# A change to a kernel

A Trainium2 kernel in Tile. Each change is traced through the code before it is run; then its result is given, and at the end why.

## The inputs

From the reference program:

~~~python
kernel_name = 'mk_seq_preln_d4_jaxref_r8_6b16f7'
~~~

The reference program's inputs, by name, type and shape:

~~~text
L0_attn_x: float32 [8, 512, 128]
L0_attn_Wq: float32 [128, 128]
L0_attn_Wk: float32 [128, 64]
L0_attn_Wv: float32 [128, 64]
L0_attn_memory: float32 [64, 64]
L0_attn_memory_norm: float32 [64]
L0_attn_memory_weight: float32 [1]
L0_ffn_gate_v: float32 [8, 128]
L0_ffn_gate_g: float32 [8]
L0_ffn_gate_b: float32 [8]
L0_ffn_w1_v: float32 [8, 512, 128]
L0_ffn_w1_g: float32 [8, 512]
L0_ffn_b1: float32 [8, 512]
L0_ffn_w2_v: float32 [8, 128, 512]
L0_ffn_w2_g: float32 [8, 128]
L0_ffn_b2: float32 [8, 128]
L1_attn_qK: float32 [128, 128]
L1_attn_qV: float32 [128, 128]
L1_attn_kK: float32 [128, 128]
L1_attn_kV: float32 [128, 128]
L1_attn_vK: float32 [128, 128]
L1_attn_vV: float32 [128, 128]
L1_attn_pK: float32 [128, 128]
L1_attn_pV: float32 [128, 128]
L1_attn_fK: float32 [512, 128]
L1_attn_fV: float32 [512, 128]
L1_ffn_Wg: float32 [128, 6]
L1_ffn_bg: float32 [6]
L1_ffn_W1: float32 [6, 128, 256]
L1_ffn_b1: float32 [6, 256]
L1_ffn_W2: float32 [6, 256, 128]
L1_ffn_b2: float32 [6, 128]
L2_attn_fw_in_w: float32 [512, 128]
L2_attn_fw_conv_w: float32 [256, 1, 4]
L2_attn_fw_conv_b: float32 [256]
L2_attn_fw_xproj_w: float32 [40, 256]
L2_attn_fw_dt_w: float32 [256, 8]
L2_attn_fw_dt_b: float32 [256]
L2_attn_fw_Alog: float32 [256, 16]
L2_attn_fw_Dp: float32 [256]
L2_attn_fw_out_w: float32 [128, 256]
L2_attn_bw_in_w: float32 [512, 128]
L2_attn_bw_conv_w: float32 [256, 1, 4]
L2_attn_bw_conv_b: float32 [256]
L2_attn_bw_xproj_w: float32 [40, 256]
L2_attn_bw_dt_w: float32 [256, 8]
L2_attn_bw_dt_b: float32 [256]
L2_attn_bw_Alog: float32 [256, 16]
L2_attn_bw_Dp: float32 [256]
L2_attn_bw_out_w: float32 [128, 256]
L2_attn_proj_w: float32 [128, 256]
L2_attn_proj_b: float32 [128]
L2_attn_ln_w: float32 [128]
L2_attn_ln_b: float32 [128]
L2_ffn_gate_W: float32 [128, 8]
L2_ffn_W1: float32 [8, 128, 64]
L2_ffn_b1: float32 [8, 64]
L2_ffn_W2: float32 [8, 64, 128]
L2_ffn_b2: float32 [8, 128]
L2_ffn_Ws1: float32 [128, 64]
L2_ffn_bs1: float32 [64]
L2_ffn_Ws2: float32 [64, 128]
L2_ffn_bs2: float32 [128]
L2_ffn_route_scale: float32 []
L3_attn_Wq: float32 [128, 128]
L3_attn_Wk: float32 [128, 128]
L3_attn_Wv: float32 [128, 128]
L3_ffn_gate_w: float32 [16, 128]
L3_ffn_expert_bias: float32 [16]
L3_ffn_w_gate: float32 [16, 128, 128]
L3_ffn_w_up: float32 [16, 128, 128]
L3_ffn_w_down: float32 [16, 128, 128]
L3_ffn_shared_gate_w: float32 [128, 128]
L3_ffn_shared_up_w: float32 [128, 128]
L3_ffn_shared_down_w: float32 [128, 128]
~~~

## The kernel

This version passes the check below. Parts that the changes do not touch are left out, as marked.

~~~python
from contextlib import ExitStack, nullcontext
import concourse.bass as bass
import concourse.tile as tile
from concourse import mybir
from concourse._compat import with_exitstack
from concourse.masks import make_identity
F32 = mybir.dt.float32
F32R = mybir.dt.float32r
BF16 = mybir.dt.bfloat16
I32 = mybir.dt.int32
AF = mybir.ActivationFunctionType
ALU = mybir.AluOpType
# ... lines 13 to 18 stand in the diff
NI = 4
D = 128
# ... lines 21 to 33 stand in the diff
        self.vp = ctx.enter_context(tc.tile_pool(name="small", bufs=2))
        self.tp = ctx.enter_context(tc.tile_pool(name="wide", bufs=NT))
        self.x = self.cp.tile([P, NB, NI, D], F32, name="xres")
        self.ident = self.cp.tile([P, P], F32, name="ident")
        make_identity(nc, self.ident)
        self.mhalf = self.cp.tile([P, 16], F32, name="mhalf")
        nc.gpsimd.memset(self.mhalf, -0.5)
        self.col = self.cp.tile(list(I["cols"].shape), F32, name="cols")
        nc.sync.dma_start(self.col, I["cols"])
        nb = I["rows"].shape[0]
        self.row = self.cp.tile([P, nb], F32, name="rows")
        nc.sync.dma_start(self.row, I["rows"].rearrange("(o n) -> o n", o=1).broadcast_to([P, nb]))
        self.cache = {}
    def at(self, t, f):
        self.todo.append((t, len(self.todo), f))
    def span(self, t0, t1, fs):
        for n, f in enumerate(fs):
            self.at(t0 + (t1 - t0) * (n + 0.5) / len(fs), f)
# ... lines 52 to 55 left out
    def nm(self, name):
        self.n += 1
        return f"{name}_{self.n}"
    def T(self, name, dtype=F32):
        return self.tp.tile([P, 512], dtype, tag="T", name=self.nm(name), bufs=NT)
    def V(self, name, shape, dtype=F32, bufs=2):
        return self.vp.tile(list(shape), dtype, tag=name, name=self.nm(name), bufs=bufs)
# ... lines 63 to 69 stand in the diff
        return self.ps("b", name)
    def pm(self, name):
        return self.ps("m", name)
    def cols(self, name, n=None):
        a, b = COLS[name]
        return self.col[:, a:b]
# ... lines 76 to 89 stand in the diff
        ap = ap if sl is None else ap[:, sl]
        w = ap.shape[-1]
# ... lines 92 to 96 left out
    def wsplit(self, w, name):
        hi, lo = self.T(name + "h", F32R), self.T(name + "l", F32R)
        self.nc.gpsimd.tensor_copy(hi, w)
        self.nc.gpsimd.tensor_tensor(lo, w, hi.bitcast(F32), ALU.subtract)
# ... lines 101 to 107 stand in the diff
        nc = self.nc
        st = self.V("lnst", [P, NI, 6])
        mv = self.V("lnmv", [P, NI, 2])
        rs = self.V("lnrs", [P, NI])
        for i in range(NI):
            nc.vector.bn_stats(st[:, i, :], src[:, i, :])
            nc.vector.bn_aggr(mv[:, i, :], st[:, i, :])
# ... lines 115 to 120 left out
    def trp(self, h, name):
        p = self.pm(name)
        for i in range(NI):
            self.tr(p[:, i * P : (i + 1) * P], h[:, i * P : (i + 1) * P])
        return p
# ... lines 126 to 132 stand in the diff
            self.cache[key] = f()
        return self.cache[key]
def blk(t, i, w=P):
    return t[:, i * w : (i + 1) * w]
def v3(t, n):
    return t.rearrange("p (i d) -> p i d", i=n)
# ... lines 139 to 156 left out
            nc.gpsimd.memset(t[:, :, 8:9], 1.0)
class AttnUnit:
# ... lines 159 to 165 stand in the diff
        def q():
            self.msp = k.msp[hg % 2]
            self.qs, self.ks = self.ops()
            p = k.pm("qstk")
# ... lines 170 to 182 stand in the diff
        return [q, kk]
    def stage_max(self):
        k, nc = self.k, self.k.nc
        st = []
        def score(i, gs):
            n = P * (i + 1) if self.causal else S
            def f():
                ps = self.pS("s")
                for o, g in enumerate(gs):
                    k.mm(ps[:, o * n : (o + 1) * n], blk(self.rq, i), self.rk[g][:, :n])
                mx = blk(self.msp, i).rearrange("p (g c) -> p g c", c=32)[:, gs[0] : gs[-1] + 1, 24]
                if self.causal:
                    for o, g in enumerate(gs):
                        junk = k.V("junk", [P, S], BF16)
                        nc.vector.tensor_tensor_reduce(
                            junk[:, :n], ps[:, o * n : (o + 1) * n], k.maskS[:, S - n :], 1.0, -3.0e38, ALU.add, ALU.max, mx[:, o : o + 1]
                        )
                else:
                    nc.vector.tensor_reduce(mx, ps[:, : len(gs) * n].rearrange("p (g t) -> p g t", t=n), AX.X, ALU.max)
# ... lines 202 to 212 left out
    def stage_prob(self):
        k, nc = self.k, self.k.nc
        st = []
        def prob(js, g):
            def f():
                ps = self.pT("t")
                pt = k.T("pt")
                o = 0
                for j in js:
                    c0 = j * P if self.causal else 0
                    n = S - c0
                    k.mm(ps[:, o : o + n], blk(self.rk[g], j), self.rq2[:, c0:], stop=not self.causal)
                    if self.causal:
# ... lines 226 to 232 stand in the diff
                if js[0] == 0:
                    self.po = k.pm("po")
                for j in js:
                    c0 = j * P if self.causal else 0
                    for g in range(4):
# ... lines 238 to 244 stand in the diff
        for js in jss:
            for g in (2, 3, 0, 1):
                st.append(prob(js, g))
            if prev is not None:
                st.append(av(prev))
            prev = js
        st.append(av(prev))
        return st
# ... lines 253 to 260 left out
def attn_layer(k, t, U, batches, prep, units_of, post):
    at = lambda t0, t1, fs: k.span(t + U * t0, t + U * t1, fs)
    for b in range(batches):
# ... lines 264 to 267 left out
        for hg, un in enumerate(units):
            u = 4 * b + hg
            at(u - 0.6, u - 0.5, un.stage_stack())
            mx = un.stage_max()
# ... lines 272 to 274 left out
        at(4 * b + 5.4, 4 * b + 7, post(b, units))
    return lambda b: t + U * (4 * b + 7)
def l0a(k, t, batches, U=15.0):
    nc = k.nc
    d0 = {}
    def setup():
        k.once("attn", lambda: attn_consts(k))
        w = k.load("l0_w")
# ... lines 283 to 289 stand in the diff
        d0["w"], d0["1-w"] = w1, w1m
    k.at(t - 4 * U, setup)
    st8 = {}
    def prep(b):
        x = k.x[:, b]
        d = st8[b] = {}
        def f0():
            d["hT"] = k.transposed(k.ln(x, "h"), "hT")
        def f1():
            p = k.pm("pq")
            k.mm(p, d0["wq"], d["hT"])
            d["q"] = k.split(p, "q")
            t, e, a, sg = k.T("et"), k.T("ee"), k.T("ea"), k.T("sg")
# ... lines 303 to 310 stand in the diff
            nc.gpsimd.tensor_scalar(a, a, -0.5, 2.0, ALU.mult, ALU.add)
            nc.gpsimd.tensor_tensor(e, e, a, ALU.mult)
            nc.gpsimd.tensor_tensor(e, e, t, ALU.mult)
            nc.gpsimd.tensor_tensor(sg, sg, e, ALU.add)
        def f2():
# ... lines 316 to 322 stand in the diff
            p = k.pm("pv")
            for i in range(NI):
                k.mm(blk(p, i, 64), blk(d["hT"], i), d0["wv"])
            for i in range(NI):
                nc.vector.tensor_copy(k.vx[b % 2][i][:, :8, :8], blk(p, i, 64).rearrange("p (h d) -> p h d", h=8))
        def f4():
            pn, pn3 = k.pm("pn"), k.pm("pn")
# ... lines 330 to 349 left out
        def f(i):
            def g():
                p, rr = attn_out(k, units, i)
                nc.vector.tensor_scalar(rr, rr, d0["1-w"], None, ALU.mult)
                t = k.V("t", [P, 16, 8])
                nc.vector.tensor_tensor(t, p[:, :, :8], rr.unsqueeze(2).broadcast_to([P, 16, 8]), ALU.mult)
                nc.gpsimd.tensor_tensor(x[:, i], x[:, i], t.rearrange("p h d -> p (h d)"), ALU.add)
            return g
# ... lines 358 to 364 left out
def topk_mask(k, sc, E, K, out=None):
    nc = k.nc
    mx = k.V(f"mx{K}", [P, NI, 8])
# ... lines 368 to 380 left out
def l0f(k, t, batches, done, Q=8.0, setup_at=0.0):
    nc, tc = k.nc, k.tc
    d0 = {"last": []}
    groups = [list(range(g, min(g + NG, batches))) for g in range(0, batches, NG)]
    def setup0():
        d0["w1"] = k.vp.tile([P, 8 * 512], F32, tag="big", name="l0f_w1", bufs=2)
        d0["w2"] = k.vp.tile([P, 8 * 512], F32, tag="big", name="l0f_w2", bufs=2)
# ... lines 388 to 415 left out
    def wscale(ss, g, out):
        n = ss.shape[1]
        nc.gpsimd.tensor_tensor(ss, ss, k.cols("half")[:, :n], ALU.pow)
# ... lines 419 to 421 left out
    def setup1(e):
        def f():
# ... lines 424 to 435 stand in the diff
        nc.vector.tensor_copy(d0["sb"][:, :, 0:4], d0["ss1"].rearrange("p (e c) -> p e c", c=4))
        nc.vector.tensor_copy(d0["sb"][:, :, 4:8], k.cols("b1").rearrange("p (e c) -> p e c", c=4))
        wscale(d0["ss2"], k.cols("g2T"), d0["ss2"])
    def setup4(e):
        def f():
# ... lines 441 to 447 stand in the diff
    def gate(g, b):
        x = k.x[:, b]
        d = d0[b] = {}
        def f():
# ... lines 452 to 456 left out
            hT = k.transposed(d["h"], "hT")
            pg = k.pm("pg")
            for i in range(NI):
                k.mm(pg[:, i * 8 : i * 8 + 8], blk(hT, i), d0["gw"])
            lg = k.V("lg", [P, NI, 8])
            nc.vector.tensor_tensor(lg, v3(pg[:, :32], NI), k.rows("gb").unsqueeze(1).broadcast_to([P, NI, 8]), ALU.add)
# ... lines 463 to 469 stand in the diff
            j = b - groups[g][0]
            topk_mask(k, lg, 8, 2, out=d0["mk", g].rearrange("p e i -> p i e")[:, NI * j : NI * (j + 1), :])
# ... lines 472 to 500 left out
            nc.vector.tensor_copy(d0["slot", g], sl)
# ... lines 502 to 511 left out
        def f():
            j = b - groups[g][0]
            for i in range(NI):
                for c in range(2):
                    o = nc.gpsimd.indirect_dma_start(
                        out=d0["hs", g],
                        out_offset=bass.IndirectOffsetOnAxis(ap=d0["slot", g][:, NI * j + i, c : c + 1], axis=0),
                        in_=blk(d0[b]["h"], i),
                        in_offset=None,
                    )
                    for q in d0["sc", g]:
                        tc.declare_no_dep(o.ins, q.ins.name, reason="two tokens' rows differ")
                    d0["sc", g].append(o)
        return f
    def quad(g, q):
        d = {}
        def f0():
# ... lines 529 to 533 left out
        def f2(j):
            def f():
# ... lines 536 to 544 left out
                w1, sb = k.T("w1t"), k.V("sbt", [P, 8])
                nc.vector.tensor_copy(w1, d0["w1"][:, bass.ds(ev * 512, 512)])
                nc.vector.tensor_copy(sb, d0["sb"].rearrange("p e c -> p (e c)")[:, bass.ds(ev * 8, 8)])
# ... lines 548 to 554 stand in the diff
                last.append((v.ins, m.ins))
            return f
        def f3():
            nc.sync.dma_start(d0["ys", g][q * 512 : (q + 1) * 512].rearrange("(j p) d -> p j d", p=P), v3(d["ys"], 4))
        return f0, [f1] + [f2(j) for j in range(4)] + [f3]
    def combine(g, b):
        x = k.x[:, b]
        def f():
            j = b - groups[g][0]
            for c in range(2):
                y = k.T("yg")
                for i in range(NI):
                    nc.gpsimd.indirect_dma_start(
                        out=blk(y, i),
                        out_offset=None,
                        in_=d0["ys", g],
                        in_offset=bass.IndirectOffsetOnAxis(ap=d0["slot", g][:, NI * j + i, c : c + 1], axis=0),
                    )
                nc.vector.tensor_tensor(x, x, v3(y, NI), ALU.add)
# ... lines 574 to 591 left out
def softmax_rows(k, ps, nset, width):
    nc = k.nc
    sc = 128 ** -0.5
    mx = k.V(f"smx{nset}", [P, nset])
    sm = k.V(f"ssm{nset}", [P, nset])
    v = ps.rearrange("p (k n) -> p k n", n=width)
    nc.vector.tensor_reduce(mx, v, AX.X, ALU.max)
    nc.vector.tensor_scalar(mx, mx, -sc, None, ALU.mult)
# ... lines 600 to 606 stand in the diff
    nc = k.nc
    d0 = {}
# ... lines 609 to 617 left out
    def prep(b):
        x = k.x[:, b]
        d = st8[b] = {}
        def f0():
# ... lines 622 to 624 left out
        def f1(i):
            def f():
                ps = k.pm("ps")
                k.mm(ps[:, :384], blk(d["hT"], i), d0["k3"])
                pr, sm = softmax_rows(k, ps[:, :384], 3, P)
                pn = k.T("pn")
                nc.gpsimd.tensor_tensor(v3(pn[:, :384], 3), v3(pr[:, :384], 3), sm.unsqueeze(2).broadcast_to([P, 3, P]), ALU.mult)
                d["pr"].append(pn)
            return f
        def pT(q):
            p = k.pm("pp")
# ... lines 636 to 642 stand in the diff
                t = pT(q)
                p = k.pm("c")
                k.mm(p, d0[w], t)
                d[key] = k.split(p, key)
            return f
        def f3():
            t = pT(2)
            p = k.pm("v")
# ... lines 651 to 659 left out
    def post(b, units):
        x = k.x[:, b]
        d = {}
        def g0(i):
            def f():
                if i == 0:
                    d["o"] = k.T("o")
                p, rr = attn_out(k, units, i)
                nc.vector.tensor_tensor(
                    blk(d["o"], i).rearrange("p (h d) -> p h d", h=16), p[:, :, :8], rr.unsqueeze(2).broadcast_to([P, 16, 8]), ALU.mult
                )
            return f
        def g1():
            oT = k.transposed(d["o"], "oT")
            ps = k.pm("pso")
# ... lines 675 to 677 left out
        def g2():
            pr, sm = d["p"]
# ... lines 680 to 687 left out
        def g3(i):
            def f():
                xin = v3(st8[b]["xin"], NI)
                ps = k.pm("pf")
                k.mm(ps, blk(d["h2T"], i), d0["fk"])
                pr, sm = softmax_rows(k, ps, 1, S)
                fT = k.transposed(pr, "fT")
                pf = k.pm("pfo")
                for c in range(4):
                    k.mm(pf[:, :D], blk(fT, c), blk(d0["fv"], c), start=(c == 0), stop=(c == 3))
                nc.vector.scalar_tensor_tensor(xin[:, i], pf[:, :D], sm, xin[:, i], ALU.mult, ALU.add)
                nc.gpsimd.tensor_tensor(x[:, i], x[:, i], xin[:, i], ALU.add)
# ... lines 700 to 702 left out
def l1f_setup(k, t):
    d0 = {}
    def f():
        d0["w1"] = [k.wsplit(w, "w1") for w in k.load_all("l1f_w1")]
        d0["w2"] = k.load_all("l1f_w2")
        d0["s"] = k.load("l1f_s")
    k.at(t, f)
    return d0
def l1f(k, b, d0):
    nc = k.nc
    x = k.x[:, b]
    d = {}
# ... lines 715 to 721 stand in the diff
        pg = k.pm("pg")
        for i in range(NI):
            k.mm(pg[:, i * 6 : i * 6 + 6], blk(hT, i), d0["s"][:, 0:6])
        lg = k.V("lg", [P, NI, 8])
        nc.vector.memset(lg[:, :, 6:], -2.9e38)
        nc.vector.tensor_tensor(lg[:, :, :6], v3(pg[:, :24], NI), k.rows("bg").unsqueeze(1).broadcast_to([P, NI, 6]), ALU.add)
# ... lines 728 to 734 stand in the diff
        nc.vector.reciprocal(sm, sm)
        nc.vector.tensor_tensor(cb, cb, sm.unsqueeze(2).broadcast_to([P, NI, 8]), ALU.mult)
    def f2():
        p = k.pm("cTp")
# ... lines 739 to 745 stand in the diff
        nc.vector.tensor_tensor(x, x, v3(pb, NI), ALU.add)
    def f3(e):
        def f():
            hh = []
            for c in range(2):
                ph = k.pa("ph")
                n = 2 * e + c
# ... lines 753 to 759 stand in the diff
                    n = 2 * e + c
                    k.mm(blk(py, i), blk(hh[c], i), blk(d0["w2"][n // 4], n % 4), start=(c == 0), stop=(c == 1))
            for i in range(NI):
                nc.vector.scalar_tensor_tensor(x[:, i], blk(py, i), d["cb"][:, i, e : e + 1], x[:, i], ALU.mult, ALU.add)
        return f
    return [f0, f1, f2], [f3(e) for e in range(6)]
def l2a_setup(k, t):
    nc = k.nc
    d0 = {}
    def f0():
# ... lines 770 to 777 left out
        for dr in range(2):
            for tt in range(2):
                cw = k.T("cw")
                nc.sync.dma_start(cw, k.I["l2_cw"][dr, tt].rearrange("(o n) -> o n", o=1).broadcast_to([P, 512]))
                wi = w[0][:, dr * 256 : (dr + 1) * 256]
                nc.gpsimd.tensor_tensor(cw.rearrange("p (t c) -> p t c", t=2), cw.rearrange("p (t c) -> p t c", t=2), wi.unsqueeze(1).broadcast_to([P, 2, 256]), ALU.mult)
# ... lines 784 to 790 stand in the diff
            nc.vector.tensor_scalar(blk(dg, q), k.ident, k.cols("dp")[:, q : q + 1], None, ALU.mult)
        w = k.load_all("l2_wo")
        p = k.pm("wf")
# ... lines 794 to 800 stand in the diff
    k.at(t + 10, f1)
    return d0
# ... lines 803 to 816 stand in the diff
    x = k.x[:, b]
    d = {}
# ... lines 819 to 852 stand in the diff
            pd = k.pm("pd")
# ... lines 854 to 862 stand in the diff
    def delta(dr, hf):
        def f():
            pt = k.pm("pt")
            k.mm(pt, blk(d0["dt"], 2 * dr + hf), d["xd", dr])
            q = 2 * dr + hf
            r = d["dl", dr, hf] = softplus(k, pt, k.cols("db")[:, q : q + 1])
            du = d["du", dr, hf] = k.T("du")
            nc.gpsimd.tensor_tensor(du, r, d["u", dr, hf], ALU.mult)
        return f
    def state(dr, n):
        def f():
            if n == 0:
                d["y", dr] = yv = [k.pa("y") for _ in range(2)]
                for hf in range(2):
                    for i in range(NI):
                        o = (i % 2) * 256 + hf * P
                        k.mm(yv[i // 2][:, o : o + P], blk(d["u", dr, hf], i), blk(d0["dg"], 2 * dr + hf), start=(hf == 0 and i % 2 == 0), stop=False)
# ... lines 880 to 894 stand in the diff
                nc.vector.tensor_tensor_scan(rv(h), rv(da), rv(db), 0.0, ALU.mult, ALU.add)
                hc = k.T("hc")
                nc.gpsimd.tensor_tensor(hc, h, cs, ALU.mult)
                last = n == 15 and hf == 1
                for i in range(NI):
                    o = (i % 2) * 256 + hf * P
                    k.tr(yv[i // 2][:, o : o + P], blk(hc, i), start=False, stop=last and i % 2 == 1)
        return f
    def gated(dr):
        def f():
            yz = []
            for q in range(2):
                yz.append(k.T("yz"))
                nc.vector.tensor_tensor(yz[q], d["y", dr][q], d["z", dr, q], ALU.mult)
            for hf in range(2):
                p = k.pm("yTp")
# ... lines 911 to 917 stand in the diff
        for i in range(NI):
            for dr in range(2):
                for hf in range(2):
                    k.mm(blk(po, i), blk(d["yT", dr, hf], i), blk(d0["wf"], 2 * dr + hf), start=(dr + hf == 0), stop=False)
            k.mm(blk(po, i), blk(d["hT"], i), d0["ph"], start=False)
        o = k.T("o")
        nc.vector.tensor_tensor(v3(o, NI), v3(po, NI), k.rows("pb").unsqueeze(1).broadcast_to([P, NI, D]), ALU.add)
        hn = v3(k.ln(v3(o, NI), "hn"), NI)
# ... lines 926 to 934 stand in the diff
    def f():
        w = k.load_all("l2f_w")
        d0["w1"] = k.wsplit(w[0], "w1")
        d0["w2"] = w[1]
        d0["ws1"] = [t[:, :P] for t in k.wsplit(w[2], "ws1")]
        d0["ws2"], d0["b2"], d0["wg"] = blk(w[2], 1), blk(w[2], 2), w[2][:, 384:392]
        d0["es"] = k.load("c_es", dtype=F32R)
        d0["cb"] = [k.T("cb") for _ in range(2)]
        for t in d0["cb"]:
            nc.gpsimd.memset(t, 0.0)
            nc.gpsimd.memset(v3(t, NI)[:, :, 8:9], 1.0)
            nc.gpsimd.memset(v3(t, NI)[:, :, 24:25], 1.0)
    k.at(t, f)
    return d0
def l2f(k, b, d0):
    nc = k.nc
    x = k.x[:, b]
    d = {}
# ... lines 953 to 966 stand in the diff
        nc.vector.tensor_tensor(mk, sc, mk, ALU.mult)
        sm = k.V("sm", [P, NI])
        nc.vector.tensor_reduce(sm, mk, AX.X, ALU.add)
        nc.vector.reciprocal(sm, sm)
        for o in (0, 16):
            nc.vector.tensor_tensor(cb[:, :, o : o + 8], mk, sm.unsqueeze(2).broadcast_to([P, NI, 8]), ALU.mult)
# ... lines 973 to 979 stand in the diff
        def f():
            ph = k.pa("ph")
# ... lines 982 to 994 stand in the diff
        for i in range(NI):
            for c in range(5):
                k.mm(blk(py, i), blk(d["hh", c], i), blk(d0["w2"], c) if c < 4 else d0["ws2"], start=(c == 0), stop=False)
            k.mm(blk(py, i), blk(d["cT"].bitcast(F32), i), d0["b2"], start=False)
        nc.vector.tensor_tensor(x, x, v3(py, NI), ALU.add)
    return [f0, f1, f2] + [f3(c) for c in range(5)] + [f4]
def l3a(k, t, batches, done, R=5.0):
    assert batches == NB
    nc = k.nc
    d0, d = {}, {}
# ... lines 1005 to 1009 left out
    k.at(min(done(0), t) - 20, setup)
    def prep(b):
        def f():
            hT = k.transposed(k.ln(k.x[:, b], "h"), "hT")
# ... lines 1014 to 1020 stand in the diff
            d["k", b] = k.T("k")
            nc.vector.tensor_copy(d["k", b], pk)
            pv = k.pm("pv")
# ... lines 1024 to 1030 stand in the diff
        def f():
            ps = [k.pa("ps") if n % 2 else k.pb("ps") for q in range(2)]
            for b in range(NB):
                k.mm(blk(ps[b // 4], b % 4), blk(d["k", b], j), blk(d["q", b], i))
            pv = [v3(t, 4) for t in ps]
            m2 = k.V("m2", [P, 2, P])
            for q in range(2):
                nc.vector.tensor_reduce(m2[:, q], pv[q].rearrange("p b s -> p s b"), AX.X, ALU.max)
            nc.vector.tensor_tensor(m2[:, 0], m2[:, 0], m2[:, 1], ALU.max)
            a = [k.T("att") for q in range(2)]
            av = [v3(t, 4) for t in a]
# ... lines 1042 to 1048 stand in the diff
            for q in range(2):
                nc.gpsimd.tensor_tensor(av[q], av[q], sm[:, 0].unsqueeze(1).broadcast_to([P, 4, P]), ALU.mult)
# ... lines 1051 to 1054 left out
    def outs(b):
        def f():
            po = k.pm("po")
            for i in range(NI):
                for j in range(NI):
                    l = blk(d["a", i, j][b // 4], b % 4) if j <= i else d0["c"]
                    k.mm(blk(po, i), l, blk(d["v", b], j), start=(j == 0), stop=(j == NI - 1))
            nc.vector.tensor_tensor(k.x[:, b], k.x[:, b], v3(po, NI), ALU.add)
# ... lines 1063 to 1070 left out
def l3f_setup(k, t):
    d0 = {}
    def load(key, n):
        def f():
            w = k.load("l3f_" + key, slice(n * 512, (n + 1) * 512))
            d0.setdefault(key, []).append(w if key == "wd" else k.wsplit(w, key))
        return f
    def f0():
        d0["gw"] = k.load("l3f_gw")[:, :16]
    k.at(t, f0)
    k.span(t, t + 60, [load(key, n) for n in range(5) for key in ("wg", "wu", "wd")])
    return d0
def l3f(k, b, d0):
    nc = k.nc
    x = k.x[:, b]
    d = {}
# ... lines 1087 to 1100 stand in the diff
        nc.vector.tensor_tensor(cb, sc, mk, ALU.mult)
        sm = k.V("sm", [P, NI])
        nc.vector.tensor_reduce(sm, cb, AX.X, ALU.add)
        nc.vector.reciprocal(sm, sm)
        nc.vector.tensor_scalar(sm, sm, 2.826, None, ALU.mult)
        nc.vector.tensor_tensor(cb, cb, sm.unsqueeze(2).broadcast_to([P, NI, 16]), ALU.mult)
    def f2(e):
        def f():
            p1, p2 = k.pa("p1"), k.pb("p2")
# ... lines 1110 to 1116 stand in the diff
                k.mm(blk(py, i), blk(hh, i), blk(d0["wd"][e // 4], e % 4))
            if e < 16:
                for i in range(NI):
                    nc.vector.scalar_tensor_tensor(x[:, i], blk(py, i), d["cb"][:, i, e : e + 1], x[:, i], ALU.mult, ALU.add)
            else:
                nc.vector.tensor_tensor(x, x, v3(py, NI), ALU.add)
        return f
    return [f0, f1], [f2(e) for e in range(17)]
# ... lines 1125 to 1127 left out
    return l0f(k, t, batches, done, setup_at=done(0) - 95)
def run_l1a(k, t, batches, done):
    return l1a(k, t, batches)
def run_l1f(k, t, batches, done, R=22.0):
    d0 = l1f_setup(k, t - 60)
    tb = [max(t + R * b, done(b) + 12) for b in range(batches)]
    for b in range(batches):
        pre, ex = l1f(k, b, d0)
# ... lines 1136 to 1155 stand in the diff
    tb = [max(t + R * b, done(b) + 12) for b in range(batches)]
    for b in range(batches):
        k.span(tb[b] - 10, tb[b] + R, l2f(k, b, d0))
    return lambda b: tb[b] + R
def run_l3a(k, t, batches, done):
    return l3a(k, t, batches, done)
def run_l3f(k, t, batches, done, R=40.0):
    d0 = l3f_setup(k, t - 80)
    tb = [max(t + R * b, done(b) + 10) for b in range(batches)]
    for b in range(batches):
        pre, ex = l3f(k, b, d0)
# ... lines 1167 to 1169 left out
LAYERS = {"l0a": run_l0a, "l0f": run_l0f, "l1a": run_l1a, "l1f": run_l1f, "l2a": run_l2a, "l2f": run_l2f, "l3a": run_l3a, "l3f": run_l3f}
@with_exitstack
def tile_layers(ctx: ExitStack, tc: tile.TileContext, I: dict, out: bass.AP, layers=tuple(LAYERS), batches=NB):
# ... lines 1173 to 1177 left out
    done = lambda b: 0.0
    t = 0.0
    for name in layers:
        done = LAYERS[name](k, t, batches, done)
# ... lines 1182 to 1197 left out
def layouts(inp):
# ... lines 1199 to 1228 left out
    st = np.zeros((128, 32, 128), f)
# ... lines 1230 to 1244 left out
    cols = {
# ... lines 1246 to 1268 left out
    rows = {
# ... lines 1270 to 1285 left out
    w1, w2 = g("L0_ffn_w1_v"), g("L0_ffn_w2_v")
# ... lines 1287 to 1301 left out
    for dr in ("fw", "bw"):
        xp = M(dr, "xproj_w")
        st = np.zeros((256, 128), f)
# ... lines 1305 to 1347 left out
~~~

## The check

Each version is built for the chip and then run in the instruction-level simulator with its race detector on. The run must end, and the outputs must be finite and agree with the reference within bounds. A version can fail by a data race, a semaphore race, a deadlock, NaN or inf, wrong values, a read of memory that it has not written, or a refusal by the build. The simulator fills memory that was never written with NaN and refuses most reads of bytes that still belong to an earlier tile. Tile gives a tile its slot at its first write; tiles of one tag take their slots in the order in which the code first writes them, while other ready work may be reordered; a deadlock over slots is found when the kernel is built. The race detector takes semaphore waits and drains, with what follows from them, as order. Queue order serves between TensorE's matmuls and transposes, except in the row-tile case below; on another engine it does not order a compute instruction's write after an earlier compute instruction's read, whatever the distance. It also counts as data races, when nothing orders them, two engines on one PSUM bank and 32-partition quadrant, reads included; two matmuls from different row tiles of one tiling mode into one bank and quadrant; and two Pool instructions in which different Q7 cores both read or both write the same 16 partitions, the cores being counted from each operand's start partition. A wait on an engine's compute instruction covers its earlier compute instructions. Most reads of SBUF or PSUM bytes last written under another tensor's name are refused, padding included.

## Change 1, to the kernel above

~~~diff
--- before.py
+++ after.py
@@ -13,6 +13,7 @@
 AX = mybir.AxisListType
 PSUM = bass.MemoryType.PSUM
 DRAM = bass.MemoryType.DRAM
+ORDER = mybir.DependencyInfo(mybir.DependencyClass.NoSync, mybir.DependencyReason.DATA)
 P = 128
 NB = 8
 S = 512
@@ -21,13 +22,15 @@
 NEG = -1.0e30
 EPS = 1e-5
 NT = 61
-PB = {"a": 3, "b": 2, "m": 3}
+PB = {"a": 2, "b": 3, "m": 3}
 class Kern:
     def __init__(self, ctx, tc, I):
         self.tc, self.nc, self.I = tc, tc.nc, I
         nc = self.nc
         self.todo = []
         self.n = 0
+        self.fresh, self.first = {}, {}
+        self.pin = False
         self.cp = ctx.enter_context(tc.tile_pool(name="const", bufs=1))
         self.psum = ctx.enter_context(tc.tile_pool(name="psum", bufs=1, space=PSUM))
         self.dram = ctx.enter_context(tc.tile_pool(name="dram", bufs=1, space=DRAM))
@@ -63,7 +66,9 @@
     def C(self, name, shape, dtype=F32):
         return self.cp.tile(list(shape), dtype, tag=name, name=self.nm(name), bufs=1)
     def ps(self, tag, name):
-        return self.psum.tile([P, 512], F32, tag=tag, name=self.nm(name), bufs=PB[tag])
+        t = self.psum.tile([P, 512], F32, tag=tag, name=self.nm(name), bufs=PB[tag])
+        self.fresh[t.tensor.name] = tag
+        return t
     def pa(self, name):
         return self.ps("a", name)
     def pb(self, name):
@@ -76,14 +81,35 @@
     def rows(self, name):
         a, b = ROWS[name]
         return self.row[:, a:b]
+    def act(self, *a, **kw):
+        i = self.nc.scalar.activation(*a, **kw)
+        if self.pin:
+            self.tc.keep_in_program_order(i)
+    def copy(self, out, in_):
+        i = self.nc.scalar.copy(out, in_)
+        if self.pin:
+            self.tc.keep_in_program_order(i)
+    def table(self, name):
+        i = self.nc.scalar.preload_act_table_set(name)
+        if self.pin:
+            self.tc.keep_in_program_order(i)
+    def pinned(self, on):
+        self.pin = on
     def mm(self, out, lhsT, rhs, start=True, stop=True):
-        return self.nc.tensor.matmul(out, lhsT=lhsT, rhs=rhs, start=start, stop=stop)
+        return self.ordered(out, self.nc.tensor.matmul(out, lhsT=lhsT, rhs=rhs, start=start, stop=stop))
+    def ordered(self, out, i):
+        tag = self.fresh.pop(out.tensor.name, None)
+        if tag is not None and self.pin:
+            if tag in self.first:
+                self.tc.add_manual_dep(i.ins, self.first[tag], ORDER, reason="order of PSUM tiles")
+            self.first[tag] = i.ins.name
+        return i
     def mm3(self, out, w, x, start=True, stop=True):
         self.mm(out, w[0], x[0], start, False)
         self.mm(out, w[0], x[1], False, False)
         self.mm(out, w[1], x[0], False, stop)
     def tr(self, out, in_, start=True, stop=True):
-        self.nc.tensor.matmul(out, lhsT=in_, rhs=self.ident, is_transpose=True, start=start, stop=stop)
+        self.ordered(out, self.nc.tensor.matmul(out, lhsT=in_, rhs=self.ident, is_transpose=True, start=start, stop=stop))
     def load(self, name, sl=None, dtype=F32):
         t = self.T(name, dtype)
         ap = self.I[name]
@@ -101,7 +127,7 @@
         return hi, lo
     def split(self, p, name):
         hi, lo = self.T(name + "h", F32R), self.T(name + "l", F32R)
-        self.nc.scalar.copy(hi, p)
+        self.copy(hi, p)
         self.nc.vector.tensor_tensor(lo, p, hi.bitcast(F32), ALU.subtract)
         return hi, lo
     def ln(self, src, name):
@@ -126,7 +152,7 @@
     def transposed(self, h, name):
         p = self.trp(h, name)
         o = self.T(name)
-        self.nc.scalar.copy(o, p)
+        self.copy(o, p)
         return o
     def once(self, key, f):
         if key not in self.cache:
@@ -159,7 +185,7 @@
     def __init__(self, k, hg, ops, vx, kvof, causal, scale):
         self.k, self.hg, self.causal, self.scale = k, hg, causal, scale
         self.ops, self.vx, self.kvof = ops, vx, kvof
-        self.pS, self.pT = (k.pb, k.pa) if causal else (k.pa, k.pb)
+        self.pS, self.pT = (k.pa, k.pb) if causal else (k.pb, k.pa)
         self.pts = {}
     def stage_stack(self):
         k, nc, hg = self.k, self.k.nc, self.hg
@@ -170,13 +196,13 @@
             for n, (sel, t) in enumerate(self.qs):
                 k.mm(p, sel[:, hg, :], t, start=(n == 0), stop=(n == len(self.qs) - 1))
             self.rq = k.T("rq", F32R)
-            nc.scalar.copy(self.rq, p)
+            k.copy(self.rq, p)
         def kk():
             p = k.pm("kstk")
             for n, (sel, t) in enumerate(self.ks):
                 k.mm(p, sel[:, hg, :], t, start=(n == 0), stop=(n == len(self.ks) - 1))
             rk = k.T("rk")
-            nc.scalar.activation(rk.bitcast(F32R), p, AF.Identity, bias=k.cols("kone"))
+            k.act(rk.bitcast(F32R), p, AF.Identity, bias=k.cols("kone"))
             self.rk = [k.T("rk4", F32R) for g in range(4)]
             for g in range(4):
                 nc.gpsimd.tensor_scalar(self.rk[g], rk, k.cols("gmask")[:, g : g + 1], 0.0, ALU.mult, ALU.add)
@@ -226,7 +252,7 @@
                         k.mm(ps[:, o : o + P], k.identb, k.maskTb, start=False)
                     self.pts[j, g] = pt[:, o : o + n]
                     o += n
-                nc.scalar.activation(pt[:, :o], ps[:, :o], AF.Exp, scale=self.scale)
+                k.act(pt[:, :o], ps[:, :o], AF.Exp, scale=self.scale)
             return f
         def av(js):
             def f():
@@ -238,7 +264,7 @@
                         k.mm(self.po[32 * g : 32 * g + 32, c0:], self.vx[j][:, self.kvof(4 * self.hg + g), :], self.pts[j, g], start=(j == 0), stop=(j == NI - 1))
                 if js[-1] == NI - 1:
                     self.ot = k.T("ot")
-                    nc.scalar.copy(self.ot, self.po)
+                    k.copy(self.ot, self.po)
             return f
         jss = ((0,), (1,), (2, 3)) if self.causal else ((0,), (1,), (2,), (3,))
         prev = None
@@ -283,7 +309,7 @@
         d0["wq"], d0["wk2"], d0["wv"], d0["mem"] = w[:, :128], w[:, 128:256], w[:, 256:320], w[:, 320:450]
         w1 = k.C("l0_w1", [P, 1])
         w1m = k.C("l0_w1m", [P, 1])
-        nc.scalar.activation(w1, k.rows("mw"), AF.Exp, scale=-1.0)
+        k.act(w1, k.rows("mw"), AF.Exp, scale=-1.0)
         nc.vector.tensor_scalar(w1, w1, 1.0, None, ALU.add)
         nc.vector.reciprocal(w1, w1)
         nc.vector.tensor_scalar(w1m, w1, -1.0, 1.0, ALU.mult, ALU.add)
@@ -303,8 +329,8 @@
             d["sg"] = sg
             nc.vector.tensor_scalar(t, p, 0.0, None, ALU.min)
             nc.vector.tensor_scalar(sg, p, 0.0, None, ALU.max)
-            nc.scalar.activation(e, t, AF.Exp)
-            nc.scalar.activation(t, t, AF.Tanh, scale=0.5)
+            k.act(e, t, AF.Exp)
+            k.act(t, t, AF.Tanh, scale=0.5)
             nc.gpsimd.tensor_scalar(e, e, 1.0, 1.0, ALU.mult, ALU.add)
             nc.gpsimd.tensor_scalar(a, t, -1.0, 1.0, ALU.mult, ALU.add)
             nc.gpsimd.tensor_tensor(a, a, e, ALU.mult)
@@ -316,7 +342,7 @@
             p = k.pm("pk")
             k.mm(p, d0["wk2"], d["hT"])
             hi = k.T("khi", F32R)
-            nc.scalar.copy(hi, p)
+            k.copy(hi, p)
             d["k"] = k.T("kst", F32R)
             nc.vector.scalar_tensor_tensor(d["k"], hi.bitcast(F32), k.cols("lomask"), p, ALU.mult, ALU.add)
         def f3():
@@ -424,12 +450,12 @@
             w = k.load("l0f_w1n", slice(e * 512, (e + 1) * 512))
             j = k.T("junk")
             for c in range(4):
-                nc.scalar.activation(blk(j, c), blk(w, c), AF.Square, accum_out=d0["ss1"][:, 4 * e + c : 4 * e + c + 1])
+                k.act(blk(j, c), blk(w, c), AF.Square, accum_out=d0["ss1"][:, 4 * e + c : 4 * e + c + 1])
         return f
     def setup2(e):
         def f():
             w = d0["w2n", e] = k.load("l0f_w2n", slice(e * 512, (e + 1) * 512))
-            nc.scalar.activation(k.T("junk"), w, AF.Square, accum_out=d0["ss2"][:, e : e + 1])
+            k.act(k.T("junk"), w, AF.Square, accum_out=d0["ss2"][:, e : e + 1])
         return f
     def setup3():
         wscale(d0["ss1"], k.cols("g1"), d0["ss1"])
@@ -441,7 +467,7 @@
             w = d0["w2n", e]
             nc.vector.tensor_scalar(w, w, d0["ss2"][:, e : e + 1], None, ALU.mult)
             p = k.trp(w, "w2T")
-            nc.scalar.copy(d0["w2"][:, e * 512 : (e + 1) * 512], p)
+            k.copy(d0["w2"][:, e * 512 : (e + 1) * 512], p)
         return f
     k.at(setup_at, setup0)
     k.span(setup_at + 1, setup_at + 100, [f(e) for e in range(8) for f in (setup1, setup2)] + [setup3] + [setup4(e) for e in range(8)])
@@ -463,7 +489,7 @@
             mxl = k.V("mxl", [P, NI])
             nc.vector.tensor_reduce(mxl, lg, AX.X, ALU.max)
             nc.vector.tensor_tensor(lg, lg, mxl.unsqueeze(2).broadcast_to([P, NI, 8]), ALU.subtract)
-            nc.scalar.activation(lg, lg, AF.Exp)
+            k.act(lg, lg, AF.Exp)
             nc.vector.tensor_reduce(mxl, lg, AX.X, ALU.add)
             nc.vector.reciprocal(mxl, mxl)
             nc.vector.tensor_tensor(lg, lg, mxl.unsqueeze(2).broadcast_to([P, NI, 8]), ALU.mult)
@@ -548,7 +574,7 @@
                 ph, hh = k.pa("ph"), k.T("hh")
                 for c in range(4):
                     k.mm(blk(ph, c), blk(w1, c), blk(d["xT"], j))
-                    nc.scalar.activation(blk(hh, c), blk(ph, c), AF.Silu, bias=sb[:, 4 + c : 5 + c], scale=sb[:, c : c + 1])
+                    k.act(blk(hh, c), blk(ph, c), AF.Silu, bias=sb[:, 4 + c : 5 + c], scale=sb[:, c : c + 1])
                 for c in range(4):
                     m = k.mm(blk(d["py"], j), blk(hh, c), d0["w2"][:, bass.ds(ep * 512 + c * P, P)], start=(c == 0), stop=(c == 3))
                 v = nc.vector.tensor_tensor(blk(d["ys"], j), blk(d["py"], j), d0["b2"][:, bass.ds(ev * P, P)], ALU.add)
@@ -600,7 +626,7 @@
     pr = k.T("spr")
     pv = pr[:, : nset * width].rearrange("p (k n) -> p k n", n=width)
     for q in range(nset):
-        nc.scalar.activation(pv[:, q, :], v[:, q, :], AF.Exp, bias=mx[:, q : q + 1], scale=sc, accum_out=sm[:, q : q + 1])
+        k.act(pv[:, q, :], v[:, q, :], AF.Exp, bias=mx[:, q : q + 1], scale=sc, accum_out=sm[:, q : q + 1])
     nc.vector.reciprocal(sm, sm)
     return pr, sm
 def l1a(k, t, batches, U=20.0):
@@ -636,7 +662,7 @@
             for i in range(NI):
                 k.tr(blk(p, i), blk(d["pr"][i], q))
             t = k.T("pT")
-            nc.scalar.copy(t, p)
+            k.copy(t, p)
             return t
         def f2(q, w, key):
             def f():
@@ -715,7 +741,7 @@
     def f0():
         p = k.trp(k.ln(x, "h"), "hTp")
         d["hT"] = k.T("hT")
-        nc.scalar.copy(d["hT"], p)
+        k.copy(d["hT"], p)
         d["hs"] = k.split(p, "hs")
     def f1():
         hT = d["hT"]
@@ -728,7 +754,7 @@
         mk, mx = topk_mask(k, lg, 8, 2)
         cb = d["cb"] = k.V("cb", [P, NI, 8])
         nc.vector.tensor_tensor(cb, lg, mx[:, :, 0:1].broadcast_to([P, NI, 8]), ALU.subtract)
-        nc.scalar.activation(cb, cb, AF.Exp)
+        k.act(cb, cb, AF.Exp)
         nc.vector.tensor_tensor(cb, cb, mk, ALU.mult)
         sm = k.V("sm", [P, NI])
         nc.vector.tensor_reduce(sm, cb, AX.X, ALU.add)
@@ -739,7 +765,7 @@
         for i in range(NI):
             k.tr(p[:8, i * P : (i + 1) * P], d["cb"][:, i, :])
         cT = k.T("cT")
-        nc.scalar.copy(cT[:8, :], p[:8, :])
+        k.copy(cT[:8, :], p[:8, :])
         pb = k.pm("pb2")
         for i in range(NI):
             k.mm(blk(pb, i), cT[:6, i * P : (i + 1) * P], d0["s"][:6, 128:256])
@@ -753,7 +779,7 @@
                 w = d0["w1"][n // 4]
                 k.mm3(ph, (blk(w[0], n % 4), blk(w[1], n % 4)), d["hs"])
                 hh.append(k.T("hh"))
-                nc.scalar.activation(hh[c], ph, AF.Gelu, bias=k.cols("l1f_b1")[:, n : n + 1])
+                k.act(hh[c], ph, AF.Gelu, bias=k.cols("l1f_b1")[:, n : n + 1])
             py = k.pb("py")
             for i in range(NI):
                 for c in range(2):
@@ -784,7 +810,7 @@
                 d0["wc"].append(k.wsplit(cw, "wc"))
     def f1():
         A = d0["A"] = k.C("l2_A", [P, 64])
-        nc.scalar.activation(A, k.cols("al"), AF.Exp)
+        k.act(A, k.cols("al"), AF.Exp)
         nc.vector.tensor_scalar(A, A, -1.0, -3.0e36, ALU.mult, ALU.max)
         dg = d0["dg"] = k.T("dg")
         for q in range(4):
@@ -794,7 +820,7 @@
         for q in range(4):
             k.mm(blk(p, q), blk(w[0], q), blk(w[1], q // 2))
         d0["wf"] = k.T("wf")
-        nc.scalar.copy(d0["wf"], p)
+        k.copy(d0["wf"], p)
         d0["ph"] = k.C("l2_ph", [P, P])
         nc.vector.tensor_tensor(d0["ph"], blk(w[1], 0), blk(w[1], 1), ALU.add)
     k.at(t, f0)
@@ -803,14 +829,14 @@
 def softplus(k, pd, bias):
     nc = k.nc
     e, l, r, w = k.T("spe"), k.T("spl"), k.T("spr"), k.T("spw")
-    nc.scalar.activation(e, pd, AF.Abs, bias=bias)
-    nc.scalar.activation(e, e, AF.Exp, scale=-1.0)
-    nc.scalar.activation(r, pd, AF.Relu, bias=bias)
-    nc.scalar.activation(l, e, AF.Ln, bias=1.0)
+    k.act(e, pd, AF.Abs, bias=bias)
+    k.act(r, pd, AF.Relu, bias=bias)
+    k.act(e, e, AF.Exp, scale=-1.0)
+    k.act(l, e, AF.Ln, bias=1.0)
     nc.vector.tensor_scalar(w, e, 1.0, -1.0, ALU.add, ALU.add)
     nc.gpsimd.tensor_tensor(l, l, w, ALU.subtract)
     nc.vector.scalar_tensor_tensor(l, l, 0.0, e, ALU.min, ALU.add)
-    nc.gpsimd.tensor_tensor(r, r, l, ALU.add)
+    nc.vector.tensor_tensor(r, r, l, ALU.add)
     return r
 def l2a(k, b, d0):
     nc = k.nc
@@ -819,34 +845,39 @@
     def f0():
         p = k.trp(k.ln(x, "h"), "hTp")
         d["hT"] = k.T("hT")
-        nc.scalar.copy(d["hT"], p)
+        k.copy(d["hT"], p)
         d["hp"] = [k.V("hp" + q, [P, S + 8], F32R) for q in "hl"]
         for t in d["hp"]:
             nc.gpsimd.memset(t[:, :4].bitcast(F32), 0.0)
             nc.gpsimd.memset(t[:, S + 4 :].bitcast(F32), 0.0)
         hi, lo = d["hs"] = [t[:, 4 : S + 4] for t in d["hp"]]
-        nc.scalar.copy(hi, p)
+        k.copy(hi, p)
         nc.vector.tensor_tensor(lo, p, hi.bitcast(F32), ALU.subtract)
     def conv(dr, hf):
         def f():
-            px = k.pm("px")
+            px = d["px", dr, hf] = k.pm("px")
             for tt in range(4):
                 o = 1 + tt if dr == 0 else 7 - tt
                 w = [q.rearrange("p (t c) -> p t c", t=2)[:, tt % 2, hf * P : (hf + 1) * P] for q in d0["wc"][2 * dr + tt // 2]]
                 k.mm3(px, w, [t[:, o : o + S] for t in d["hp"]], start=(tt == 0), stop=(tt == 3))
-            u = d["u", dr, hf] = k.T("u")
-            q = 2 * dr + hf
-            nc.scalar.activation(u, px, AF.Silu, bias=k.cols("cb")[:, q : q + 1])
         return f
     def zz(dr, q):
         def f():
-            pz = k.pm("pz")
+            pz = d["pz", dr, q] = k.pm("pz")
             wz = [t[:, dr * 256 : (dr + 1) * 256] for t in d0["wz"]]
             for j in range(2):
                 h = [blk(t, 2 * q + j) for t in d["hs"]]
                 k.mm3(blk(pz, j, 256), h, wz)
-            z = d["z", dr, q] = k.T("z")
-            nc.scalar.activation(z, pz, AF.Silu)
+        return f
+    def silus(*what):
+        def f():
+            for c, dr, j in what:
+                t = d[c, dr, j] = k.T(c)
+                if c == "u":
+                    k.act(t, d["px", dr, j], AF.Silu, bias=k.cols("cb")[:, 2 * dr + j : 2 * dr + j + 1])
+                else:
+                    k.act(t, d["pz", dr, j], AF.Silu)
+            k.table("natural_log_exp_and_others")
         return f
     def xproj(dr):
         def f():
@@ -854,9 +885,9 @@
             for hf in range(2):
                 k.mm(pd, blk(d0["xp"], 2 * dr + hf), d["u", dr, hf], start=(hf == 0), stop=(hf == 1))
             bh = k.T("bh", F32R)
-            nc.scalar.copy(bh, pd)
+            k.copy(bh, pd)
             xd = d["xd", dr] = k.T("xd")
-            nc.scalar.copy(xd, pd)
+            k.copy(xd, pd)
             bc = d["bc", dr] = k.T("bc", F32R)
             nc.vector.scalar_tensor_tensor(bc, bh.bitcast(F32), k.cols("bcm"), pd, ALU.mult, ALU.add)
         return f
@@ -880,15 +911,15 @@
             yv = d["y", dr]
             pb = k.pb("pb")
             k.mm(pb, blk(d0["sel"], n), d["bc", dr])
-            pc = k.pm("pc")
+            pc = k.pb("pc")
             k.mm(pc, blk(d0["sel"], 16 + n), d["bc", dr])
             cs = k.T("cs")
-            nc.scalar.copy(cs, pc)
+            k.copy(cs, pc)
             for hf in range(2):
                 rv = (lambda t: t) if dr == 0 else (lambda t: t[:, ::-1])
                 da = k.T("da")
                 q = (2 * dr + hf) * 16 + n
-                nc.scalar.activation(da, d["dl", dr, hf], AF.Exp, scale=d0["A"][:, q : q + 1])
+                k.act(da, d["dl", dr, hf], AF.Exp, scale=d0["A"][:, q : q + 1])
                 db = k.T("db")
                 nc.vector.tensor_tensor(db, d["du", dr, hf], pb, ALU.mult)
                 h = k.T("hst")
@@ -911,7 +942,7 @@
                 for i in range(NI):
                     k.tr(blk(p, i), yz[i // 2][:, (i % 2) * 256 + hf * P : (i % 2) * 256 + (hf + 1) * P])
                 yT = d["yT", dr, hf] = k.T("yT")
-                nc.scalar.copy(yT, p)
+                k.copy(yT, p)
         return f
     def out():
         po = k.pm("po")
@@ -926,9 +957,14 @@
         nc.gpsimd.tensor_tensor(hn, hn, k.rows("lw").unsqueeze(1).broadcast_to([P, NI, D]), ALU.mult)
         nc.gpsimd.tensor_tensor(hn, hn, k.rows("lb").unsqueeze(1).broadcast_to([P, NI, D]), ALU.add)
         nc.gpsimd.tensor_tensor(x, x, hn, ALU.add)
-    pre0 = [f0, conv(0, 0), conv(0, 1), zz(0, 0), zz(0, 1), xproj(0), delta(0, 0), delta(0, 1)]
-    pre1 = [conv(1, 0), conv(1, 1), zz(1, 0), zz(1, 1), xproj(1), delta(1, 0), delta(1, 1)]
-    return pre0, pre1, [state(0, n) for n in range(16)], [state(1, n) for n in range(16)], gated(0), gated(1), out
+    pre = [
+        (0, f0), (5, conv(0, 0)), (8, conv(0, 1)), (11, zz(0, 0)), (18, silus(("u", 0, 0), ("u", 0, 1), ("z", 0, 0))),
+        (19, xproj(0)), (24, delta(0, 0)), (28, delta(0, 1)),
+        (38, conv(1, 0)), (41, conv(1, 1)), (44, zz(0, 1)), (51, silus(("u", 1, 0), ("u", 1, 1), ("z", 0, 1))),
+        (52, xproj(1)), (57, delta(1, 0)), (61, delta(1, 1)),
+        (72, zz(1, 0)), (74, zz(1, 1)), (79, silus(("z", 1, 0), ("z", 1, 1))),
+    ]
+    return pre, [state(dr, n) for dr in range(2) for n in range(16)], [gated(0), gated(1)], out
 def l2f_setup(k, t):
     nc = k.nc
     d0 = {}
@@ -953,14 +989,14 @@
     def f0():
         p = k.trp(k.ln(x, "h"), "hTp")
         d["hT"] = k.T("hT")
-        nc.scalar.copy(d["hT"], p)
+        k.copy(d["hT"], p)
         d["hs"] = k.split(p, "hs")
     def f1():
         pg = k.pm("pg")
         for i in range(NI):
             k.mm(pg[:, i * 8 : i * 8 + 8], blk(d["hT"], i), d0["wg"])
         sc = k.V("lg", [P, NI, 8])
-        nc.scalar.activation(sc, v3(pg[:, :32], NI), AF.Sigmoid)
+        k.act(sc, v3(pg[:, :32], NI), AF.Sigmoid)
         nc.vector.tensor_scalar(sc, sc, k.rows("rs"), None, ALU.mult)
         mk, _ = topk_mask(k, sc, 8, 2)
         cb = v3(d0["cb"][b % 2], NI)
@@ -973,7 +1009,7 @@
     def f2():
         p = k.trp(d0["cb"][b % 2], "cTp")
         hi = k.T("cTh", F32R)
-        nc.scalar.copy(hi, p)
+        k.copy(hi, p)
         d["cT"] = k.T("cT", F32R)
         nc.vector.scalar_tensor_tensor(d["cT"], hi.bitcast(F32), k.cols("esm"), p, ALU.mult, ALU.add)
     def f3(c):
@@ -982,13 +1018,13 @@
             hh = d["hh", c] = k.T("hh")
             if c < 4:
                 k.mm3(ph, [blk(t, c) for t in d0["w1"]], d["hs"])
-                nc.scalar.activation(hh, ph, AF.Gelu, bias=k.cols("l2f_b1")[:, c : c + 1])
+                k.act(hh, ph, AF.Gelu, bias=k.cols("l2f_b1")[:, c : c + 1])
                 pc = k.pb("pc")
                 k.mm(pc, blk(d0["es"], c), d["cT"])
                 nc.vector.tensor_tensor(hh, hh, pc, ALU.mult)
             else:
                 k.mm3(ph, d0["ws1"], d["hs"])
-                nc.scalar.activation(hh, ph, AF.Gelu, bias=k.cols("bs1"))
+                k.act(hh, ph, AF.Gelu, bias=k.cols("bs1"))
         return f
     def f4():
         py = k.pm("py")
@@ -1014,7 +1050,7 @@
             pq = k.pm("pq")
             k.mm(pq, d0["wq"], hT)
             d["q", b] = k.T("q")
-            nc.scalar.copy(d["q", b], pq)
+            k.copy(d["q", b], pq)
             pk = k.pm("pk")
             for j in range(NI):
                 k.mm(blk(pk, j), hT[:, j::4], d0["wk"])
@@ -1024,7 +1060,7 @@
             for i in range(NI):
                 k.mm(blk(pv, i), blk(hT, i), d0["wv"])
             d["v", b] = k.T("v")
-            nc.scalar.copy(d["v", b], pv)
+            k.copy(d["v", b], pv)
         return f
     def block(i, j, n):
         sc = 128 ** -0.5
@@ -1042,7 +1078,7 @@
             sm = k.V("s2", [P, 2, P])
             for q in range(2):
                 nc.vector.tensor_tensor(av[q], pv[q], m2[:, 0].unsqueeze(1).broadcast_to([P, 4, P]), ALU.subtract)
-                nc.scalar.activation(a[q], a[q], AF.Exp, scale=sc)
+                k.act(a[q], a[q], AF.Exp, scale=sc)
                 nc.vector.tensor_reduce(sm[:, q], av[q].rearrange("p b s -> p s b"), AX.X, ALU.add)
             nc.vector.tensor_tensor(sm[:, 0], sm[:, 0], sm[:, 1], ALU.add)
             nc.vector.reciprocal(sm[:, 0], sm[:, 0])
@@ -1087,14 +1123,14 @@
     def f0():
         p = k.trp(k.ln(x, "h"), "hTp")
         d["hT"] = k.T("hT")
-        nc.scalar.copy(d["hT"], p)
+        k.copy(d["hT"], p)
         d["hs"] = k.split(p, "hs")
     def f1():
         pg = k.pm("pg")
         for i in range(NI):
             k.mm(pg[:, i * 16 : i * 16 + 16], blk(d["hT"], i), d0["gw"])
         sc, se = k.V("sc16", [P, NI, 16]), k.V("se16", [P, NI, 16])
-        nc.scalar.activation(sc, v3(pg[:, :64], NI), AF.Sigmoid)
+        k.act(sc, v3(pg[:, :64], NI), AF.Sigmoid)
         nc.vector.tensor_tensor(se, sc, k.rows("eb").unsqueeze(1).broadcast_to([P, NI, 16]), ALU.add)
         mk, _ = topk_mask(k, se, 16, 8)
         cb = d["cb"] = k.V("cb16", [P, NI, 16])
@@ -1110,7 +1146,7 @@
             k.mm3(p1, [blk(t, e % 4) for t in d0["wg"][e // 4]], d["hs"])
             k.mm3(p2, [blk(t, e % 4) for t in d0["wu"][e // 4]], d["hs"])
             hh = k.T("hh")
-            nc.scalar.activation(hh, p1, AF.Silu)
+            k.act(hh, p1, AF.Silu)
             nc.vector.tensor_tensor(hh, hh, p2, ALU.mult)
             py = k.pm("py")
             for i in range(NI):
@@ -1136,20 +1172,20 @@
         k.span(tb[b] - 10, tb[b], pre)
         k.span(tb[b], tb[b] + R, ex)
     return lambda b: tb[b] + R
-def run_l2a(k, t, batches, done, R=100.0):
-    d0 = l2a_setup(k, t - 60)
+def run_l2a(k, t, batches, done, R=98.0):
+    d0 = l2a_setup(k, t - 160)
     tb = [max(t + R * b, done(b) + 20) for b in range(batches)]
-    H = R / 2
+    k.at(tb[0] - 96, lambda: k.pinned(True))
     for b in range(batches):
-        pre0, pre1, st0, st1, g0, g1, out = l2a(k, b, d0)
+        pre, st, gated, out = l2a(k, b, d0)
         u = tb[b]
-        k.span(u - 0.9 * H, u - 2, pre0)
-        k.span(u + 0.1 * H, u + H - 2, pre1)
-        k.span(u, u + H, st0)
-        k.span(u + H, u + R, st1)
-        k.at(u + H + 4, g0)
-        k.at(u + R + 4, g1)
+        for dt, f in pre:
+            k.at(u - 95 + dt, f)
+        k.span(u, u + R, st)
+        k.at(u + R / 2 + 0.5, gated[0])
+        k.at(u + R + 0.5, gated[1])
         k.at(u + R + 8, out)
+    k.at(tb[-1] + R + 9, lambda: k.pinned(False))
     return lambda b: tb[b] + R + 12
 def run_l2f(k, t, batches, done, R=20.0):
     d0 = l2f_setup(k, t - 60)
~~~

### Trace

1. Hunks in order.
 - `ORDER`: a NoSync dependency constant.
 - `PB`: tag a goes 3→2, b 2→3, m stays 3; 8 banks in all. New fields are `fresh`, `first`, `pin`.
 - `ps` records each new PSUM tile's name.
 - `act`, `copy` and `table` wrap ScalarE instructions, with `keep_in_program_order` while `pin` is set. `mm` and `tr` go through `ordered`, which links the first writes of consecutive tiles of one tag.
 - `AttnUnit`: `pS`/`pT` swap a and b.
 - Many hunks only turn `nc.scalar` calls into `k.act`/`k.copy`.
 - `softplus`: Relu moves before Exp; the last add goes from Pool to VectorE.
 - `l2a`: `conv` and `zz` leave their results in m banks (`d["px"]`, `d["pz"]`); `silus` evacuates them later and then calls `table`. `pc` moves from tag m to b. `pre` becomes a list of offsets.
 - `run_l2a`: R=98, setup at t-160, pre at `u - 95 + dt`, `gated` at u+R/2+0.5 and u+R+0.5, pinning from `tb[0] - 96` to `tb[-1] + R + 9`.

2. Is the bank total legal? 2+3+3 = 8 banks of 2 KiB per partition, which is exactly PSUM. It closes.

3. Attention tags: the causal form has pS=a (2), pT=b (3); the other has pS=b (3), pT=a (2). Each score tile was in a tag of 2 or 3 before and follows its count. The swap alone preserves the depths.

4. `softplus`: Relu reads `pd` into `r`, Exp overwrites only `e`, and Ln reads `e`. Values are unchanged. The VectorE add has two SBUF operands, which is legal.

5. Tag a with two slots: `state(dr, 0)` takes both as `y`, and they are held until `gated(dr)`. With 32 states over 98, state number m is at u + 98(m+0.5)/32. The last of direction 0 (m=15) is at u+47.47, `gated(0)` at u+49.5, and `state(1, 0)` (m=16) at u+50.53. `gated(1)` at u+98.5 precedes the next batch's first state at u+99.53. The two pairs do not overlap in code order. Another layer's `ph` in this window would be a hazard. How `t` advances between layers is in left-out lines, so no fault is claimed from that.

6. Does the earlier prep read `x` before `l1f` finishes it? The first read is at u-95. The old first item was at about u-45+43·0.5/8 = u-42, with the floor `done(b) + 20`, so the passing code needs `t` at least about 42 after `done(0)`. Whether it is 95 after rests on the left-out update of `t`. This stays open; it is not counted as a fault.

7. Tag b in a state: `pb`, then `pc`. Each is a short tile: `cs` is copied from `pc`, and `db` reads `pb` twice. Three slots allow one to be prefetched. No later code is needed to free them except that state's own instructions.

8. Tag m, first group. Take a middle batch at u whose successor has u' = u+98; its pre runs at u' - 95 + dt = u+3+dt. `f0` is at u+3, `conv(0, 0)` at u+8, `conv(0, 1)` at u+11, `zz(0, 0)` at u+14, and `silus` at u+21. The two `px` and one `pz` fill all three m slots from u+14 to u+21. Other m users nearby are the previous batch's `gated(1)` at u+0.5 and `out` at u+8. `out` ties with `conv(0, 0)` and has a lower `len(self.todo)` index, so it comes first; even reversed, two slots would be left for it. `state` no longer uses m, because of `pc = k.pb("pc")`. This group has room.

9. Second group: `(38, conv(1, 0))` at u+41, `(41, conv(1, 1))` at u+44, `(44, zz(0, 1))` at u+47, and `silus(("u", 1, 0), ("u", 1, 1), ("z", 0, 1))` at u+54. Three m tiles are open from u+47 to u+54, and their only readers are the three `k.act` calls in that `silus`. Is any m tile first written between? `k.at(u + R / 2 + 0.5, gated[0])` falls at u+49.5 and contains `p = k.pm("yTp")`, a fourth m tile. Its transposes need a slot, and all three slots belong to tiles freed only by the `silus` at u+54.

10. Could that `silus` be issued ahead to free one? Its inputs are ready (matmuls at u+41 to u+47). But `k.at(tb[0] - 96, lambda: k.pinned(True))` holds, and both sides are pinned: `gated(0)` ends in `k.copy(yT, p)` and `silus` uses `k.act`. Both call `keep_in_program_order`, so the copy at u+49.5 must precede the Silu at u+54. The Trainium skill's page on PSUM also gives ScalarE's queue as strict FIFO, so nothing overtakes once that order is fixed.

11. The cycle is: the `yTp` transpose waits for an m slot; the slot waits for the `px` Silu; the Silu follows `copy(yT, p)` on ScalarE; that copy waits for the `yTp` transpose. Moving `yTp` ahead of the `px` tiles is excluded: tiles of one tag are first written in code order, and `ordered` adds the same edge.

12. Does it occur on a real trip? For batch 0 running with batch 1's pre, with tb[0]=t and tb[1]=t+98: the convs are at t+41 and t+44, `zz` at t+47, `gated(0)` at t+49.5 and `silus` at t+54. It recurs for each batch but the last, which has no successor. It would vanish only if `done(b) + 20` pushed tb[1] later than t+98, which nothing printed suggests: `l1f` steps by only 22.

13. Third group: `zz(1, 0)` at u+75, `zz(1, 1)` at u+77, `silus` at u+82. Two slots are held, and no `gated` falls inside. `xproj(1)` at u+55 and the deltas at u+60 and u+64 come after the second `silus`. These have room.

14. Weighing: the slot cycle of steps 9 to 11 follows from printed offsets and `PB["m"]` = 3, does not depend on timing, and would be met while the kernel is built. The points left open in steps 5 and 6 are only possible. The new method names on `tc` and `nc.scalar` have no printed definition, a small residual risk of refusal. The forecast is a deadlock over the m slots at `gated(0)` of the first batch.

Verdict before the run: it deadlocks (chance of passing: 8 in 100).

### Result

The version deadlocked.

~~~text
DeadlockException: Deadlock detected!
Tile hph_6498_21829 (needed by I-21831, InstMemset from kernel.py::851) is waiting for a slot of tag 'hph' of pool 'small' (bufs=2); all of that tag's slots are held by hph_5811_19440, hph_6074_20599.
Tile hpl_6499_21830 (needed by I-21833, InstMemset from kernel.py::851) is waiting for a slot of tag 'hpl' of pool 'small' (bufs=2); all of that tag's slots are held by hpl_5812_19441, hpl_6075_20600.
Tile lnmv_6493_21805 (needed by I-21808, InstBNStatsAggregate from kernel.py::140) is waiting for a slot of tag 'lnmv' of pool 'small' (bufs=2); all of that tag's slots are held by lnmv_5994_20245, lnmv_6069_20575.
Tile pg_5939_20029 (needed by I-20030, InstMatmult from kernel.py::99) is waiting for a slot of tag 'm' of pool 'psum' (bufs=3); all of that tag's slots are held by px_5913_19892, px_5919_19930, pz_5933_19997.
Tile ph_5961_20112 (needed by I-20113, InstMatmult from kernel.py::99) is waiting for a slot of tag 'a' of pool 'psum' (bufs=2); all of that tag's slots are held by ph_5946_20058, ph_5948_20064.
If the tiles on a line above must be live at the same time, raise bufs= for their tag or give some of them another tag.
  line 1380, in kernel: with _tile.TileContext(nc) as tc:
~~~

## Trying a fix

The "m" line shows `pg_5939` waiting while `px_5913`, `px_5919` and `pz_5933` hold all three slots. The name counts fit the second group, `conv(1, 0)`, `conv(1, 1)`, `zz(0, 1)`, with `pg` likely from `l1f`'s `f1`, still running. Only `silus` at offset 51 frees those slots; the pinned Exp on `cb`, which needs `pg`, precedes it in ScalarE's order. The Gelus queue behind that Exp, so `ph_5961` waits for tag a. Change 1's three-tile hold under pinning set this off. The `yTp` of step 9 would meet the same hold in later batches. The repair here is to leave one m slot free in this window. Moving `zz(0, 1)` to the third group does so for both users; its `z` is needed only at `gated(0)`.

~~~diff
--- before.py
+++ after.py
@@ -961,7 +961,7 @@
         (0, f0), (5, conv(0, 0)), (8, conv(0, 1)), (11, zz(0, 0)), (18, silus(("u", 0, 0), ("u", 0, 1), ("z", 0, 0))),
         (19, xproj(0)), (24, delta(0, 0)), (28, delta(0, 1)),
-        (38, conv(1, 0)), (41, conv(1, 1)), (44, zz(0, 1)), (51, silus(("u", 1, 0), ("u", 1, 1), ("z", 0, 1))),
+        (38, conv(1, 0)), (41, conv(1, 1)), (51, silus(("u", 1, 0), ("u", 1, 1))),
         (52, xproj(1)), (57, delta(1, 0)), (61, delta(1, 1)),
-        (72, zz(1, 0)), (74, zz(1, 1)), (79, silus(("z", 1, 0), ("z", 1, 1))),
+        (72, zz(1, 0)), (74, zz(1, 1)), (76, zz(0, 1)), (79, silus(("z", 1, 0), ("z", 1, 1), ("z", 0, 1))),
     ]
     return pre, [state(dr, n) for dr in range(2) for n in range(16)], [gated(0), gated(1)], out
~~~

The second group now holds two m slots, so `pg`, `cTp`, `pb2` and each `yTp` pass in turn through the third. The third group holds three only from offset 76 to 79; the name counts put the last `l1f` m tile before that, and no `gated` or `out` falls inside. `z` is ready long before `gated(0)`. The 61 "T" slots and the pinned tail under `l2f` are untested, a moderate risk. Chance of passing: 77 in 100.

The patched version passed the check.

The run confirms that the patched version gets through the build and the check; it was not run on a chip. The patch cures the fault for the check and keeps pinning and grouped Silus, giving up only `zz(0, 1)`'s place beside the direction-1 convs. That no `l1f` tile of tag `m` meets the third group rests on left-out lines. The `yTp` stall was never seen alone, so its cure is not proven separately.

## Why change 1 failed

The deciding rule is the check's: tiles of one tag are first written in code order. The calls of `keep_in_program_order` in the change, by their name, fix ScalarE's order as well. An entry that comes between a tile's write and its pinned read, takes a tile of the same tag and feeds an instruction pinned before that read therefore needs a slot that is free without that read. Before the change, `conv` and `zz` each ran their Silu right after their own matmuls, in one entry, and nothing was pinned.

On a chip. The build stops while the instructions are being ordered, so no program exists and nothing reaches a chip.

The trace in hindsight. The mechanism was right, the place was not. Steps 9 to 11 decided it: three `m` tiles open, a fourth user, pinned ScalarE order. Step 14's "at `gated(0)` of the first batch" is false: the message shows `pg_5939` waiting for the slot, and no `yTp` is listed. By the name counts the stall is likely in batch 0's second group, before any state. The `yTp` cycle of steps 9 to 11, in batch 1's second group, was not reached; the patched version holds two `m` tiles there and leaves it a slot. Steps 8 to 13 take only the pre of a batch that follows another. They leave out batch 0's own pre, which by the name counts runs beside `l1f`, and so miss the `pg` that stalled. Steps 5 and 6 left open what rests on the update of `t`; the patched version passed with their lines unchanged, so neither was a fault for the check.

To carry over. When a change splits the write and the read of PSUM tiles into separate schedule entries and pins the reader's order, list every user of that tag that can fall between them and feeds, directly or not, an instruction pinned before that read, tiles of neighbouring layers included. Compare the most tiles that must be held at once with the tag's slots; users that free their tiles in turn can share one slot.
